# A change to a kernel

A Trainium2 kernel in Tile for eight cores. Each change is traced through the code before it is run; then its result is given, and at the end why.

## The inputs

From the reference program:

~~~python
kernel_name = 'mk_adj_resnorm_d2_adj_r2_6adcec'
_drawn_inputs = setup_float32
def setup_float32(seed: int=0):
    np.random.seed(seed)
    _w = jnp.asarray
    def _rec_inputs():
        import jax
        import jax.numpy as jnp
        _gk = jax.random.key(0)
        x = -0.0002928 + 1 * jax.random.normal(jax.random.fold_in(_gk, 1), (8192, 128), jnp.float32)
        _a = jax.random.bernoulli(jax.random.fold_in(_gk, 2), 0.000488281, (8192, 8192))
        _a = jnp.logical_or(_a, jnp.eye(8192, dtype=bool))
        _af = _a.astype(jnp.float32)
        _af = _af * jax.random.uniform(jax.random.fold_in(_gk, 3), (8192, 8192), jnp.float32, 0.05, 6.10351e-05)
        adj = _af
        return (x, adj)
    x, adj = _rec_inputs()
    def _L0_gnn_setup():
        import jax, jax.numpy as jnp
        import numpy as np
        N_NODES = 8192
        D_FEAT = 128
        key = jax.random.key(0)
        k1, k2, k3, k4 = jax.random.split(key, 4)
        X = jax.random.normal(k1, (N_NODES, D_FEAT), dtype=jnp.float32)
        A_hat = jax.random.uniform(k2, (N_NODES, N_NODES), dtype=jnp.float32) / N_NODES
        w = jax.random.uniform(k3, (N_NODES,), dtype=jnp.float32)
        W_agg = jax.random.normal(k4, (D_FEAT, D_FEAT), dtype=jnp.float32) / np.sqrt(D_FEAT)
        return {'X': X, 'A_hat': A_hat, 'w': w, 'W_agg': W_agg}
    _L0_gnn_all = _L0_gnn_setup()
    _L0_gnn_in = {k: v for k, v in _L0_gnn_all.items() if k in ('w', 'W_agg')}
    del _L0_gnn_all
    def _L1_gnn_setup():
        import jax, jax.numpy as jnp
        import numpy as np
        N = 8192
        F_IN = 128
        F_OUT = 128
        EPS = 0.0001
        key = jax.random.key(0)
        k1, k2, k3 = jax.random.split(key, 3)
        features = jax.random.normal(k1, (N, F_IN), dtype=jnp.float32)
        adj = jax.random.uniform(k2, (N, N), dtype=jnp.float32)
        limit = float(np.sqrt(6.0 / (F_IN + F_OUT)))
        weight = jax.random.uniform(k3, (F_IN, F_OUT), dtype=jnp.float32, minval=-limit, maxval=limit)
        return {'features': features, 'adj': adj, 'weight': weight}
    _L1_gnn_all = _L1_gnn_setup()
    _L1_gnn_in = {k: v for k, v in _L1_gnn_all.items() if k in ('weight',)}
    del _L1_gnn_all
    return {'x': x, 'adj': adj, 'L0_gnn_w': _L0_gnn_in['w'], 'L0_gnn_W_agg': _L0_gnn_in['W_agg'], 'L1_gnn_weight': _L1_gnn_in['weight']}
def setup_float32(seed=0):
    import zlib
    import numpy as np
    out = dict(_drawn_inputs(seed))
    spreads = {}
    factors = {}
    for name, (base, spread) in spreads.items():
        noise = np.random.default_rng([zlib.crc32(name.encode()), seed]).standard_normal(out[name].shape)
        drawn = base * np.exp(spread * noise) if base else spread * noise
        out[name] = jnp.asarray(drawn.astype(out[name].dtype))
    for name, factor in factors.items():
        out[name] = (out[name] * factor).astype(out[name].dtype)
    return out
def setup_inputs():
    return {k: jnp.asarray(v).astype(jnp.bfloat16) for k, v in setup_float32(0).items()}
~~~

## The kernel

This version passes the check below.

~~~python
from contextlib import ExitStack
import concourse.bass as bass
from concourse import mybir
from concourse.libnrt import PhysicalAddress, get_dma_mask_from_physical, logical_to_physical_core_id
F32 = mybir.dt.float32
BF16 = mybir.dt.bfloat16
ACTF = mybir.ActivationFunctionType
ALU = mybir.AluOpType
ENG = mybir.EngineType
NB = 4
NK = 8
NR = 8
P = 128
NSTAGE = 7
SPLIT = 48
XG = ((0, 2), (2, 5), (5, 8))
NG = len(XG)
NF = 2
ARRIVED = 3 * 16 + 4 * 8
def input_shard_spec():
    return {
        "adj": (("core_a", "core_b", "hbm"), None),
        "x": (("core_a", "core_b", "hbm"), None),
        "L0_gnn_w": (("core_a", "core_b", "hbm"),),
    }
class Plan:
    def __init__(self, ahead):
        self.tasks = {}
        self.ahead = ahead
    def add(self, name, eng, dur, deps=(), prio=0, lat=0.0, emit=None):
        self.tasks[name] = dict(eng=eng, dur=dur, deps=list(deps), prio=prio, lat=lat, emit=emit, n=len(self.tasks))
    def order(self):
        done, start, free = {}, {}, {}
        left = dict(self.tasks)
        while left:
            best = {}
            for name, t in left.items():
                if any(d not in done for d in t["deps"]):
                    continue
                ready = max([done[d] for d in t["deps"]], default=0.0)
                if t["eng"] == "dma" and t["prio"] and next(n for n in left if left[n]["eng"] == "dma" and left[n]["prio"]) != name:
                    continue
                best.setdefault(t["eng"], []).append((ready, name))
            pick = None
            for eng, c in best.items():
                f = free.get(eng, 0.0)
                s = max(f, min(r for r, _ in c))
                seen = s
                if eng in self.ahead:
                    urgent = [(left[n]["prio"], max(f, r)) for r, n in c if left[n]["prio"] <= 0 and r <= s + self.ahead[eng]]
                    if urgent:
                        seen = s = min(urgent)[1]
                    else:
                        seen = s + self.ahead[eng]
                name = min((n for r, n in c if r <= s), key=lambda n: (left[n]["prio"], left[n]["n"]))
                if pick is None or (seen, left[name]["n"]) < pick[:2]:
                    pick = (seen, left[name]["n"], name, s)
            name, s = pick[2:]
            t = left.pop(name)
            start[name] = s
            free[t["eng"]] = s + t["dur"]
            done[name] = s + t["dur"] + t["lat"]
        return sorted(start, key=lambda n: (start[n], self.tasks[n]["n"])), start
def kernel(tc, ins, outs):
    nc = tc.nc
    x, adj, wv, W0, W1 = (ins[k] for k in ("x", "adj", "L0_gnn_w", "L0_gnn_W_agg", "L1_gnn_weight"))
    out = outs[0]
    x_k = x[:, :].rearrange("(p e) d -> p (e d)", p=P, e=NK)
    w_k = wv[:].rearrange("(p e) -> p e", p=P, e=NK)
    a_k = adj[:, :].rearrange("(qq ii e) (r q c) -> e qq q ii r c", qq=4, ii=32, e=NK, r=NR, q=4, c=256)
    o_k = out[:, :].rearrange("(r p e) d -> p r e d", r=NR, p=P, e=NK)
    with ExitStack() as es:
        const = es.enter_context(tc.tile_pool(name="const", bufs=1))
        stage = es.enter_context(tc.tile_pool(name="stage", bufs=NSTAGE))
        work = es.enter_context(tc.tile_pool(name="work", bufs=2))
        ps0 = es.enter_context(tc.tile_pool(name="ps0", bufs=2, space=bass.MemoryType.PSUM))
        ps1 = es.enter_context(tc.tile_pool(name="ps1", bufs=1, space=bass.MemoryType.PSUM))
        psw = es.enter_context(tc.tile_pool(name="psw", bufs=2, space=bass.MemoryType.PSUM))
        Xs = const.tile([P, NR, NK, P], BF16, name="Xs")
        Xf = Xs[:].rearrange("p r e d -> p (r e d)")
        X1 = const.tile([P, NK, NR, P], BF16, name="X1")
        At = [const.tile([P, 32, 2, 4, 32], F32, name=f"At{b}") for b in range(NB)]
        w0 = const.tile([P, P], BF16, name="w0")
        w1 = const.tile([P, P], BF16, name="w1")
        w1l = const.tile([P, P], BF16, name="w1l")
        w1e = const.tile([P, P + 1], BF16, name="w1e")
        xo = const.tile([P, NK, P], BF16, name="xo")
        wl = const.tile([P, NK], BF16, name="wl")
        sg = const.tile([P, NK], F32, name="sg")
        sc = const.tile([P, NK], F32, name="sc")
        sel = const.tile([P, 1], F32, name="sel")
        eps = const.tile([P, 1], F32, name="eps")
        dmy = const.tile([P, 1], F32, name="dmy")
        wrm = const.tile([P, 4 * P], BF16, name="wrm")
        x1o = const.tile([P, NK, P], BF16, name="x1o")
        snd = [const.tile([P, P], BF16, name=f"snd{k}") for k in range(NK)]
        ones = const.tile([P, P], F32, name="ones")
        part = const.tile([P, 2, 4], F32, name="part")
        rows = const.tile([P, 4, 32], F32, name="rows")
        diag = const.tile([P, 32], F32, name="diag")
        inv = const.tile([P, P], F32, name="inv")
        xe = const.tile([P, P], F32, name="xe")
        hc = const.tile([P, P], BF16, name="hc")
        osd = [const.tile([P, 2, P], BF16, name=f"osd{b}") for b in range(NB)]
        yp = [const.tile([P, P], BF16, name=f"yp{n}") for n in range(2)]
        acc1 = [ps1.tile([P, 2, P], F32, name=f"acc1_{k}") for k in range(NB)]
        nc.vector.memset(eps[:], 1e-5)
        nc.vector.memset(wrm[:], 0.0)
        nc.gpsimd.memset(ones[:], 1.0)
        for y in yp:
            nc.gpsimd.memset(y[:], 1.0)
        for k in range(NK):
            nc.gpsimd.memset(snd[k][:, P - 1:P], 1.0)
        nc.gpsimd.iota(sel[:], pattern=[[0, 1]], base=-(P - 1), channel_multiplier=1, allow_small_or_imprecise_dtypes=True)
        cc = es.enter_context(tc.collective(
            replica_groups=[list(range(8))], shared_outs=[X1[:], Xs[:]], sems=2 * NK + 1 + NG))
        es.enter_context(tc.manual_schedule(engines={ENG.PE, ENG.DVE, ENG.Activation, ENG.Pool}))
        def consts():
            nc.scalar.activation(sg[:], wl[:], ACTF.Sigmoid)
            nc.scalar.activation(dmy[:], eps[:], ACTF.Abs_reciprocal_sqrt)
            nc.vector.tensor_scalar(sc[:], sg[:], -1.0, 2.0, op0=ALU.mult, op1=ALU.add)
        def late_consts():
            nc.gpsimd.dma_start(out=w1[:], in_=W1[:, :])
            nc.gpsimd.dma_start(out=w1l[:], in_=W1[P - 1:P, :].broadcast_to([P, P]))
            nc.gpsimd.tensor_sub(w1e[:, :P], w1[:], w1l[:])
            nc.gpsimd.tensor_scalar(w1e[:, P:], sel[:], 0.0, None, op0=ALU.is_equal)
            nc.gpsimd.iota(rows[:], pattern=[[-32, 4], [-1, 32]], base=0, channel_multiplier=1, allow_small_or_imprecise_dtypes=True)
            nc.gpsimd.tensor_scalar(rows[:], rows[:], 0.0, None, op0=ALU.is_equal)
            nc.gpsimd.tensor_add(rows[:, :2], rows[:, :2], rows[:, 2:])
            nc.gpsimd.tensor_add(diag[:], rows[:, 0], rows[:, 1])
        def moving(b):
            return At[b][:].rearrange("p t c a i -> p t (c a i)").bitcast(BF16).rearrange("p t (i two) -> p t i two", two=2)
        T = {}
        def everywhere(sends):
            for arm in tc.SwitchCoreId([ENG.Pool]):
                me = arm.logical % NR
                for slot, src, sem in sends:
                    sides = {}
                    for r in range(NR):
                        phys = logical_to_physical_core_id(arm.logical - me + r, arm.node_id_4)
                        pa = PhysicalAddress.from_phys(phys, node_id=arm.node_id_4)
                        mask = get_dma_mask_from_physical(arm.pa.phys, phys)
                        sides.setdefault(mask, []).append(bass.Dst(slot(me)) if r == me else bass.Dst(
                            slot(me), rid=pa.rid, pnc=pa.pnc, write_sem=sem.sem))
                    for mask in sorted(sides):
                        cc.remote_dma_fused([bass.RemoteDMATransfer(
                            srcs=[bass.Src(src)], dsts=sides[mask], dma_engine_mask=mask)])
        def gather_x():
            xf = xo[:].rearrange("p e d -> p (e d)")
            nc.sync.dma_start(out=xf, in_=x_k)
            everywhere([(lambda me, e0=e0, e1=e1: Xf[:, (me * NK + e0) * P:(me * NK + e1) * P],
                         xf[:, e0 * P:e1 * P], cc.sems[2 * NK + 1 + g]) for g, (e0, e1) in enumerate(XG)])
            for g, (e0, e1) in enumerate(XG):
                cc.wait_inc(cc.sems[2 * NK + 1 + g], ARRIVED, acquire=[Xs[:, :, e0:e1]])
            nc.gpsimd.dma_start(out=wl[:], in_=w_k)
            nc.gpsimd.dma_start(out=w0[:], in_=W0[:, :])
        def load_a(k, qq):
            st = T["st", k, qq] = stage.tile([P, NR, 256], BF16, name="st")
            for q in range(4):
                nc.sync.dma_start(out=st[32 * q:32 * q + 32], in_=a_k[k, qq, q])
        def transpose(k, qq, h):
            nc.vector.transpose(
                At[k // 2][:, 16 * h:16 * h + 16, k % 2, qq].rearrange("p (r b) i -> p r b i", b=NB),
                T["st", k, qq][:, 4 * h:4 * h + 4].rearrange("p r c -> p (r c)").bitcast(F32).rearrange(
                    "p (r jj b) -> p r b jj", r=4, b=NB))
        def l0(k, h, steps):
            if ("acc", k) not in T:
                T["acc", k] = ps0.tile([P, 8, 64], F32, name="acc0")
            acc = T["acc", k]
            Ab = moving(k // 2)
            c0 = (k % 2) * P + 64 * h
            for r, e in steps:
                nc.tensor.matmul(acc[:, h], Xs[:, r, e], Ab[:, r * 4 + e // 2, c0:c0 + 64, e % 2],
                                 start=(r == 0 and e == 0 and h == 0),
                                 stop=(r == NR - 1 and e == NK - 1), skip_group_check=True)
        def copy0(k):
            y = T["y", k] = work.tile([P, P], BF16, name="y0")
            nc.scalar.copy(y[:], T["acc", k][:, 0:2].rearrange("p h i -> p (h i)"))
        def mmz0(k):
            z = T["z", k] = psw.tile([P, 4 * P], F32, name="z")
            nc.tensor.matmul(z[:, :P], T["y", k][:], w0[:], start=True, stop=True)
        def relu0(k):
            t = T["t", k] = work.tile([P, P], F32, name="t0")
            nc.scalar.activation(t[:], T["z", k][:, :P], ACTF.Relu, scale=sg[:, k:k + 1])
        def stats(h, key, p0=0, p1=P):
            tag = str(key[0])
            st = work.tile([P, 6], F32, name=f"bs{tag}")
            mv = work.tile([P, 2], F32, name=f"mv{tag}")
            nc.vector.bn_stats(st[p0:p1], h[p0:p1])
            nc.vector.bn_aggr(mv[p0:p1], st[p0:p1])
            T[key] = [h, mv]
        def root(key, p0=0, p1=P):
            rs = work.tile([P, 1], F32, name=f"rs{key[0]}")
            nc.scalar.activation(rs[p0:p1], T[key][1][p0:p1, 1:2], ACTF.Abs_reciprocal_sqrt, bias=eps[p0:p1])
            T[key].append(rs)
        def normal(eng, dst, w, key, p0=0, p1=P):
            h, mv, rs = T[key]
            eng.tensor_scalar(dst, h[p0:p1, :w], mv[p0:p1, 0:1], rs[p0:p1], op0=ALU.subtract, op1=ALU.mult)
        def ln0(k):
            h_ = work.tile([P, P], F32, name="h0")
            nc.vector.scalar_tensor_tensor(h_[:], xo[:, k], sc[:, k:k + 1], T["t", k][:], op0=ALU.mult, op1=ALU.add)
            stats(h_, (0, k))
        def exch(k):
            h_, mv, rs = T[0, k]
            if k < NF:
                everywhere([(lambda me: X1[:, k, me], snd[k][:], cc.sems[k])])
                inc = ARRIVED
            else:
                inc = cc.remote_dma_broadcast_einops(X1[:, k], snd[k][:], remote_sem=cc.sems[k], repeat="R p d -> S p R d")
            nc.gpsimd.tensor_scalar(x1o[:, k], h_[:], mv[:, 0:1], rs[:], op0=ALU.subtract, op1=ALU.mult)
            if k == NK - 1:
                nc.gpsimd.tensor_scalar(xe[:], x1o[:, k], 1e-4, None, op0=ALU.add)
            cc.wait_inc(cc.sems[k], inc, acquire=[X1[:, k]])
        A = lambda n, h: (n, acc1[n][:, h])
        pieces = [(i, 0, P, A(i % 4, i // 4)) for i in range(NK - 1)]
        pieces += [(NK - 1, SPLIT, P, A(3, 1)), (NK - 1, 0, SPLIT, A(1, 0))]
        NI = len(pieces)
        started = set()
        def columns(n):
            _, p0, p1, _ = pieces[n]
            return [(a, a + 64) for a in (0, 64)] if p1 - p0 == P else [(p0, p1)]
        def l1(k, n, a, z):
            i, p0, p1, (bank, acc) = pieces[n]
            Ab = moving(i // 2)
            c0 = (i % 2) * P
            bank = (bank, n == NI - 1)
            for r in range(NR):
                nc.tensor.matmul(acc[:, a:z], X1[:, k, r], Ab[:, r * 4 + k // 2, c0 + a:c0 + z, k % 2],
                                 start=bank not in started, stop=k == NK - 1 and r == NR - 1, skip_group_check=True)
                started.add(bank)
        def rowsum(qq, h):
            st = T["st", NK - 1, qq][:, 4 * h:4 * h + 4]
            nc.scalar.activation(st, st, ACTF.Copy, accum_out=part[:, h, qq:qq + 1])
        def spread():
            nc.gpsimd.tensor_add(part[:, 0], part[:, 0], part[:, 1])
            nc.gpsimd.tensor_tensor(rows[:], diag[:].unsqueeze(1).to_broadcast([P, 4, 32]),
                                    part[:, 0].unsqueeze(2).to_broadcast([P, 4, 32]), op=ALU.mult)
        def total():
            T["sum"] = ps0.tile([P, 8, 64], F32, name="acc0")
            nc.tensor.matmul(T["sum"][:, 0:2].rearrange("p h i -> p (h i)"), ones[:],
                             rows[:].rearrange("p q i -> p (q i)"), start=True, stop=True)
        def invert():
            nc.vector.reciprocal(inv[:], T["sum"][:, 0:2].rearrange("p h i -> p (h i)"))
        def scale1(n):
            _, p0, p1, (_, acc) = pieces[n]
            y = T["y1", n] = yp[n - NI]
            nc.vector.tensor_tensor(y[:, p0:p1], acc[:, p0:p1], inv[:, p0:p1], op=ALU.mult)
        def last1(n):
            p1 = pieces[n][2]
            h_ = work.tile([P, P], F32, name="h1")
            nc.vector.scalar_tensor_tensor(h_[:p1], T["z1", n][:p1, :P], 0.0, xe[:p1], op0=ALU.max, op1=ALU.add)
            stats(h_, (1, n), 0, p1)
        def centre(n):
            p1 = pieces[n][2]
            h, mv = T[1, n][:2]
            nc.vector.tensor_scalar(hc[:p1], h[:p1], mv[:p1, 0:1], None, op0=ALU.subtract)
        def finish(n, dst):
            p1 = pieces[n][2]
            nc.vector.tensor_scalar(dst, hc[:p1], T[1, n][2][:p1], None, op0=ALU.mult)
        def copy1(n):
            _, p0, p1, (_, acc) = pieces[n]
            y = T["y1", n] = work.tile([P, P], BF16, name="y1")
            nc.scalar.copy(y[:, p0:p1], acc[:, p0:p1])
        def mmz1(n):
            z = T["z1", n] = psw.tile([P, 4 * P], F32, name="z")
            nc.tensor.matmul(z[:, :P + 1], T["y1", n][:], w1e[:], start=True, stop=True)
        def recip1(n):
            p0, p1 = 0, pieces[n][2]
            rr = T["rr", n] = work.tile([P, 1], F32, name="rr")
            nc.vector.reciprocal(rr[p0:p1], T["z1", n][p0:p1, P:P + 1])
        def relu1(n):
            p0, p1 = 0, pieces[n][2]
            t = T["t1", n] = work.tile([P, P], F32, name="t1")
            z, rr = T["z1", n], T["rr", n]
            nc.scalar.activation(t[p0:p1], z[p0:p1, :P], ACTF.Relu, scale=rr[p0:p1])
        def ln1(n):
            i, p0, p1 = pieces[n][0], 0, pieces[n][2]
            h_ = work.tile([P, P], F32, name="h1")
            nc.vector.scalar_tensor_tensor(h_[p0:p1], T["t1", n][p0:p1], 1e-4, x1o[p0:p1, i], op0=ALU.add, op1=ALU.add)
            stats(h_, (1, n), p0, p1)
        def store(n):
            i, p0, p1, _ = pieces[n]
            b, c = i // 2, i % 2
            if b < NB - 1:
                if c == 0:
                    return
                Ost = Xf[:, 2048 * b:2048 * b + 2048].rearrange("p (r c d) -> p r c d", r=NR, c=2)
                inc = cc.remote_dma_broadcast_einops(Ost, osd[b][:], remote_sem=cc.sems[NK + n], repeat="R p c d -> S p R c d")
                cc.wait_inc(cc.sems[NK + n], inc, acquire=[Ost])
                nc.sync.dma_start(out=o_k[:, :, 2 * b:2 * b + 2].rearrange("p r e d -> p r (e d)"),
                                  in_=Ost.rearrange("p r c d -> p r (c d)"))
                return
            Ost = Xf[:, 2048 * b:2048 * b + 2048].rearrange("p (r c d) -> p r c d", r=NR, c=2)
            mine = Ost[p0:p1, :, c]
            inc = cc.remote_dma_broadcast_einops(mine, osd[b][p0:p1, c], remote_sem=cc.sems[NK + n], repeat="R p d -> S p R d")
            cc.wait_inc(cc.sems[NK + n], inc, acquire=[mine])
            if c == 1:
                for a, z in ((p0, p0 + 32), (p0 + 32, p1)):
                    nc.sync.dma_start(out=o_k[a:z, :, 2 * b:2 * b + 2].rearrange("p r e d -> p r (e d)"),
                                      in_=Ost[a:z].rearrange("p r c d -> p r (c d)"))
        def warm(n):
            for _ in range(n):
                nc.tensor.matmul(acc1[3][:].rearrange("p a i -> p (a i)"), wrm[:, :P], wrm[:, :2 * P], start=True, stop=True)
        gather_x()
        warm(52)
        pl = Plan({"dve": 0.45, "pe": 0.05, "act": 1.0})
        halves = [(k, qq) for k in range(NK) for qq in range(4)]
        loads = [("A", n) for n in range(32)]
        small = {}
        pl.add("start", "dma", 1.15 + 0.76)
        for g, (e0, e1) in enumerate(XG):
            pl.add(("X", g), "p2p", (4.5 if g == 0 else 0.0) + 1.2 * (e1 - e0))
        pl.add("own", "own", 3.5)
        for g in range(NG):
            pl.add(("S", g), "dma", 0.2 * (XG[g][1] - XG[g][0]), ["own"])
        for ld in loads:
            deps = [("T", ld[1] - NSTAGE, 1)] if ld[0] == "A" and ld[1] >= NSTAGE else []
            for q in range(3):
                pl.add(ld + (q,), "dma", 0.397 + small.get(ld, 0), deps, prio=1)
            emit = lambda kq=halves[ld[1]]: load_a(*kq)
            pl.add(ld, "dma", 0.397 + small.get(ld, 0), deps, prio=1, lat=1.0)
            pl.add(("I",) + ld, "sp", 0.1, deps, emit=emit)
        pl.add("C", "dve", 0.1, [("X", NG - 1)], emit=consts)
        pl.add("W", "pool", 2.0, [("x", 3)], emit=late_consts)
        for n, (k, qq) in enumerate(halves):
            for h in range(2):
                pl.add(("T", n, h), "dve", 0.61, [("A", n)], prio=1, lat=0.12, emit=lambda k=k, qq=qq, h=h: transpose(k, qq, h))
        for k in range(NK):
            for h in range(2):
                td = [("T", 4 * k + 2 * h + a, c) for c in range(2) for a in range(2)]
                if k < 2:
                    for g, (e0, e1) in enumerate(XG):
                        steps = [(r, e) for r in range(NR) for e in range(e0, e1)]
                        pl.add(("M", k, h, g), "pe", 0.265 * (e1 - e0), td + [("X", g)], prio=1,
                               emit=lambda k=k, h=h, steps=steps: l0(k, h, steps))
                else:
                    for c in range(2):
                        steps = [(r, e) for r in range(4 * c, 4 * c + 4) for e in range(NK)]
                        pl.add(("M", k, h, c), "pe", 1.06, td[:2 * c + 2], prio=1,
                               emit=lambda k=k, h=h, steps=steps: l0(k, h, steps))
            md = [m for m in pl.tasks if m[0] == "M" and m[1] == k]
            pl.add(("c0", k), "act", 0.36, md, lat=0.18, emit=lambda k=k: copy0(k))
            pl.add(("z0", k), "pe", 0.07, [("c0", k)], lat=0.2, emit=lambda k=k: mmz0(k))
            pl.add(("r0", k), "act", 0.25, [("z0", k), "C"], lat=0.2, emit=lambda k=k: relu0(k))
            pl.add(("n0", k), "dve", 0.8, [("r0", k)], lat=0.2, prio=1, emit=lambda k=k: ln0(k))
            pl.add(("q0", k), "act", 0.19, [("n0", k)], lat=0.14, emit=lambda k=k: root((0, k)))
            pl.add(("e0", k), "dve", 0.26, [("q0", k)], lat=0.0, prio=0 if k < NF else 1, emit=lambda k=k: normal(nc.vector, snd[k][:, :P - 1], P - 1, (0, k)))
            pl.add(("x", k), "pool", 0.1, [("e0", k)], lat=1.4, emit=lambda k=k: exch(k))
            pl.add(("d", k), "dma", 0.23 if k < NF else 0.73, [("x", k)], lat=2.2 if k < NF else 0.55, prio=0)
            for n, (i, p0, p1, _) in enumerate(pieces):
                for a, z in columns(n):
                    pl.add(("L", k, n, a), "pe", max(0.204, 0.00414 * (z - a)), [("d", k)] + [("T", 4 * i + c, 1) for c in range(a // 32, (z + 31) // 32)],
                           prio=2 + n + k / 100, emit=lambda k=k, n=n, a=a, z=z: l1(k, n, a, z))
        for qq in range(4):
            for h in range(2):
                pl.add(("R", qq, h), "act", 1.45, [("T", 4 * NK - 4 + qq, h)], lat=0.1, prio=2, emit=lambda qq=qq, h=h: rowsum(qq, h))
        pl.add("rows", "pool", 0.7, [("R", qq, h) for qq in range(4) for h in range(2)], lat=0.1, emit=spread)
        pl.add("sum", "pe", 0.3, ["rows", ("c0", NK - 2)], lat=0.2, emit=total)
        pl.add("inv", "dve", 0.9, ["sum"], lat=0.1, emit=invert)
        for n, (i, p0, p1, _) in enumerate(pieces):
            cols, p0 = columns(n), 0
            dst = osd[i // 2][:p1, i % 2]
            zd = [("c1", n)] + ([("b1" if n < NI else "n1", n - 2)] if n >= 2 else [])
            ld = [("L", k, n, a) for k in range(NK) for a, _ in cols]
            if n < NI - 2:
                pl.add(("c1", n), "act", 0.36, ld, lat=0.18, emit=lambda n=n: copy1(n))
                pl.add(("z1", n), "pe", 0.07, zd, lat=0.1, emit=lambda n=n: mmz1(n))
                pl.add(("a1", n), "dve", 0.1, [("z1", n), "W"], lat=0.1, emit=lambda n=n: recip1(n))
                pl.add(("b1", n), "act", 0.25, [("a1", n)], lat=0.2, emit=lambda n=n: relu1(n))
                pl.add(("n1", n), "dve", 0.75, [("b1", n)], lat=0.2, emit=lambda n=n: ln1(n))
                pl.add(("q1", n), "act", 0.19, [("n1", n)], lat=0.14, emit=lambda n=n, p0=p0, p1=p1: root((1, n), p0, p1))
                pl.add(("e1", n), "dve", 0.26, [("q1", n)],
                       emit=lambda n=n, p0=p0, p1=p1, dst=dst: normal(nc.vector, dst, P, (1, n), p0, p1))
            else:
                pl.add(("c1", n), "dve", 0.2, ld + ["inv"], lat=0.18, emit=lambda n=n: scale1(n))
                pl.add(("z1", n), "pe", 0.07, zd, lat=0.2, emit=lambda n=n: mmz1(n))
                pl.add(("n1", n), "dve", 0.75, [("z1", n)], lat=0.12, emit=lambda n=n: last1(n))
                pl.add(("q1", n), "act", 0.19, [("n1", n)], lat=0.14, emit=lambda n=n, p0=p0, p1=p1: root((1, n), p0, p1))
                if n == NI - 1:
                    pl.add(("h1", n), "dve", 0.26, [("n1", n)], emit=lambda n=n: centre(n))
                    pl.add(("e1", n), "dve", 0.16, [("q1", n), ("h1", n)], emit=lambda n=n, dst=dst: finish(n, dst))
                else:
                    pl.add(("e1", n), "dve", 0.26, [("q1", n)],
                           emit=lambda n=n, p0=p0, p1=p1, dst=dst: normal(nc.vector, dst, P, (1, n), p0, p1))
            pl.add(("s", n), "pool", 0.1, [("e1", n)], lat=2.0, emit=lambda n=n: store(n))
        for t in ("c1", "z1", "n1", "q1", "h1", "e1"):
            pl.tasks[t, NI - 1]["prio"] = -1
        seq, start = pl.order()
        pe_free = None
        for name in seq:
            t = pl.tasks[name]
            if t["eng"] == "pe":
                if pe_free is not None and start[name] - pe_free > 1.0:
                    warm(int((start[name] - pe_free - 0.3) / 0.131))
                pe_free = start[name] + t["dur"]
            if pl.tasks[name]["emit"]:
                pl.tasks[name]["emit"]()
~~~

## The check

Each version is built for the chip and then run in the instruction-level simulator with its race detector on. The run must end, and the outputs must be finite and agree with the reference within bounds. A version can fail by a data race, a semaphore race, a deadlock, NaN or inf, wrong values, a read of memory that it has not written, or a refusal by the build. The simulator fills memory that was never written with NaN and refuses most reads of bytes that still belong to an earlier tile. Tile gives a tile its slot at its first write; tiles of one tag take their slots in the order in which the code first writes them, while other ready work may be reordered; a deadlock over slots is found when the kernel is built. The race detector takes semaphore waits and drains, with what follows from them, as order. Queue order serves between TensorE's matmuls and transposes, except in the row-tile case below; on another engine it does not order a compute instruction's write after an earlier compute instruction's read, whatever the distance. It also counts as data races, when nothing orders them, two engines on one PSUM bank and 32-partition quadrant, reads included; two matmuls from different row tiles of one tiling mode into one bank and quadrant; and two Pool instructions in which different Q7 cores both read or both write the same 16 partitions, the cores being counted from each operand's start partition. A wait on an engine's compute instruction covers its earlier compute instructions. Most reads of SBUF or PSUM bytes last written under another tensor's name are refused, padding included.

## Change 1, to the kernel above

~~~diff
--- before.py
+++ after.py
@@ -353,7 +353,7 @@
                            prio=2 + n + k / 100, emit=lambda k=k, n=n, a=a, z=z: l1(k, n, a, z))
         for qq in range(4):
             for h in range(2):
-                pl.add(("R", qq, h), "act", 1.45, [("T", 4 * NK - 4 + qq, h)], lat=0.1, prio=2, emit=lambda qq=qq, h=h: rowsum(qq, h))
+                pl.add(("R", qq, h), "act", 1.05, [("T", 4 * NK - 4 + qq, h)], lat=0.1, prio=0.5, emit=lambda qq=qq, h=h: rowsum(qq, h))
         pl.add("rows", "pool", 0.7, [("R", qq, h) for qq in range(4) for h in range(2)], lat=0.1, emit=spread)
         pl.add("sum", "pe", 0.3, ["rows", ("c0", NK - 2)], lat=0.2, emit=total)
         pl.add("inv", "dve", 0.9, ["sum"], lat=0.1, emit=invert)
@@ -363,12 +363,12 @@
             zd = [("c1", n)] + ([("b1" if n < NI else "n1", n - 2)] if n >= 2 else [])
             ld = [("L", k, n, a) for k in range(NK) for a, _ in cols]
             if n < NI - 2:
-                pl.add(("c1", n), "act", 0.36, ld, lat=0.18, emit=lambda n=n: copy1(n))
+                pl.add(("c1", n), "act", 0.36, ld, lat=0.18, prio=1, emit=lambda n=n: copy1(n))
                 pl.add(("z1", n), "pe", 0.07, zd, lat=0.1, emit=lambda n=n: mmz1(n))
                 pl.add(("a1", n), "dve", 0.1, [("z1", n), "W"], lat=0.1, emit=lambda n=n: recip1(n))
-                pl.add(("b1", n), "act", 0.25, [("a1", n)], lat=0.2, emit=lambda n=n: relu1(n))
+                pl.add(("b1", n), "act", 0.25, [("a1", n)], lat=0.2, prio=1, emit=lambda n=n: relu1(n))
                 pl.add(("n1", n), "dve", 0.75, [("b1", n)], lat=0.2, emit=lambda n=n: ln1(n))
-                pl.add(("q1", n), "act", 0.19, [("n1", n)], lat=0.14, emit=lambda n=n, p0=p0, p1=p1: root((1, n), p0, p1))
+                pl.add(("q1", n), "act", 0.19, [("n1", n)], lat=0.14, prio=1, emit=lambda n=n, p0=p0, p1=p1: root((1, n), p0, p1))
                 pl.add(("e1", n), "dve", 0.26, [("q1", n)],
                        emit=lambda n=n, p0=p0, p1=p1, dst=dst: normal(nc.vector, dst, P, (1, n), p0, p1))
             else:
@@ -385,6 +385,10 @@
             pl.add(("s", n), "pool", 0.1, [("e1", n)], lat=2.0, emit=lambda n=n: store(n))
         for t in ("c1", "z1", "n1", "q1", "h1", "e1"):
             pl.tasks[t, NI - 1]["prio"] = -1
+        for n in range(2, NI):
+            for t, last in (("c1", "z1"), ("b1", "n1"), ("n1", "e1")):
+                if (t, n) in pl.tasks:
+                    pl.tasks[t, n]["deps"].append((last, n - 2))
         seq, start = pl.order()
         pe_free = None
         for name in seq:
~~~

### Trace

1. The diff, hunk by hunk.
 - `("R", qq, h)`: planned duration 1.45 to 1.05, prio 2 to 0.5. `rowsum` reads and rewrites `st` of k=7 and writes `part`.
 - `("c1", n)`, `("b1", n)`, `("q1", n)` for n < NI-2 = 7: prio 0 to 1 on ACT. They touch tags `y1`, `t1`, `rs1` and banks `acc1`, `z`.
 - New loop, n = 2..8: `c1,n` after `z1,n-2`, `b1,n` after `n1,n-2`, `n1,n` after `e1,n-2`.
 No shape, semaphore, tag or instruction operand changes; only emission order does.

2. Can `order()` lack a candidate? NI = 9. First trip: `c1,2` after `z1,0`, `b1,2` after `n1,0`, `n1,2` after `e1,0`. Middle, n=5: predecessors from piece 3. Last, n=8: `c1,8` after `z1,6`, `n1,8` after `e1,6`; `b1,7` and `b1,8` do not exist, and `if (t, n) in pl.tasks` skips them. Every predecessor belongs to a smaller piece, and the old `zd` edges also point to n-2. The graph stays acyclic.

3. Emission sorts by start. A dependent starts no earlier than its predecessor's end, and durations are positive, so `T[...]` entries exist before use. `T["st",7,qq]` comes from `load_a`, ahead of `A` and `T`, on which R depends.

4. Does the earlier `rowsum` collide with the transpose? It rewrites `st[:, 4h:4h+4]` in place; its dep `("T", 28+qq, h)` is the reader of that same half. The other half is disjoint. No load follows A31, so no stage slot waits on it. The copy is BF16 to BF16, hence the values persist; `part[:, h, qq]` gets each of 8 columns once. The write after the DVE read is a dependency that Tile tracks.

5. Slots, two per `work` tag. `y1`: writer `c1,n`, old reader `z1,n-2`, now an edge. `t1`: writer `b1,n`, reader `n1,n-2`, an edge. `h1` and `mv1`: written in `n1,n`, last read by `e1,n-2`, an edge. `rs1`: `q1,n` follows `n1,n`, hence `e1,n-2`. `rr`: `a1,n` follows `z1,n`, which follows `b1,n-2`. For pieces 7 and 8, y comes from `yp` and needs no slot. `z` is covered by `zd`. Thus new writers follow old readers in emission; no slot cycle forms in layer 1.

6. Layer 0 tags: `c0`, `r0`, `q0` keep prio 0, which the ACT look-ahead calls urgent, above R at 0.5 as above R at 2. Pieces k and k-2 are roughly two groups of eight transposes apart. `total` takes the third `acc0` slot use, after `c0,6` by its dep; it follows all R, hence T31.

7. Do delayed `c1`s let a later matmul destroy an unread sum? Piece 8 restarts bank 1 half 0, where piece 1 lay, and no edge names `c1,1`. Its L prio is 10.0 upward, behind every other ready L. Planned PE work before `d,7` is about 34 us for M plus up to 30 us for L, against 51 us of loads, so PE carries a backlog of several microseconds past `d,7`. R totals 8.4 us from T28 on and should end near `d,7`, about 7 us after T31. `c1,1` then needs only its L and 0.36 us of ACT, and has no new edge. Piece 8 remains last; piece 5's sums in bank 1 are complete too, by the same prio. This closes by estimate.

8. `warm` writes `acc1[3]` with `start=True` wherever PE is planned idle over 1.0 us. Could the new edge `c1,7` after `z1,5` leave piece 7's sum exposed to zeros? A gap would have to fall after L of piece 7 and before `scale1(7)`. While L work of pieces 6 to 8 is queued PE has no such gap; `z1,5` needs `c1,5`, ready before the 2.6 us of piece 7. `inv` comes from `sum`, which shorter, more urgent R tend to bring earlier. A harmful gap is unlikely, though the full plan is not computed here.

9. PSUM between engines: `copy1` against L in the same bank is within one tensor, tracked by Tile, waiting on earlier emission only. Pool: `spread` keeps its operands from partition 0. Stores: `store(3)` sends both halves of `osd[1]`; `e1,2` precedes `e1,3` through tie order by index, and semaphores `NK + n` are untouched.

10. Forecast: no certain fault; the new edges mirror slot reuse. The riskiest access is piece 8's restart of bank 1 over piece 1's sum, held by `prio=2 + n + k / 100` and the PE backlog. A shifted plan giving wrong values is the residual risk; a pass is expected.

Verdict before the run: it passes the check (chance of passing: 80 in 100).

### Result

The version passed the check.

## Why change 1 passed

A near version deadlocked:

~~~text
concourse.bass_interp.DeadlockException: Deadlock detected!
Tile h1_7561 (needed by I-7562, InstTensorScalarPtr from kernel.py::279) is waiting for a slot of tag 'h1' (without tag= or offset=, a tile's tag is its name) of pool 'work' (bufs=2); all of that tag's slots are held by h1_7495, h1_7525.
If the tiles on a line above must be live at the same time, raise bufs= for their tag or give some of them another tag.
Core 0, ins I-7565, InstBNStats from kernel.py::189 deadlocked waiting for instruction I-7562, InstTensorScalarPtr from kernel.py::279 to complete in instruction I-7565
[cut]
~~~

From that version to this one:

~~~diff
--- before.py
+++ after.py
@@ -386,4 +386,8 @@
         for t in ("c1", "z1", "n1", "q1", "h1", "e1"):
             pl.tasks[t, NI - 1]["prio"] = -1
+        for n in range(2, NI):
+            for t, last in (("c1", "z1"), ("b1", "n1"), ("n1", "e1")):
+                if (t, n) in pl.tasks:
+                    pl.tasks[t, n]["deps"].append((last, n - 2))
         seq, start = pl.order()
         pe_free = None
~~~

The riskiest place is tag `h1` of pool `work`, with `bufs=2`. `ln1` or `last1` writes a new `h1` inside `n1,n`; the tile two pieces back is last read by `normal` in `e1,n-2`. Both run on DVE, and `manual_schedule` lists DVE, so its queue follows emission order. If `n1,n` is emitted before both `e1,n-2` and `e1,n-1`, while their two tiles hold both slots, the write waits for a slot that only a later instruction of the same queue can free.

The near version did that. Its message shows I-7562 waiting for `h1_7561` while `h1_7495` and `h1_7525` hold both slots, with `InstBNStats` I-7565 stuck behind it. It does not number the pieces, but line 279 is the write in `ln1`, and the only reader of such an `h1` tile outside its own `n1` is `normal` in its `e1`, on the same DVE queue; so the holders' `e1` had not run.

The line `("n1", "e1")`, added through `deps.append((last, n - 2))`, puts `e1,n-2` ahead of `n1,n` in the plan and so in emission. The rule comes from the message and the code: on an in-order queue, a tile's last reader must be emitted before the write that reuses its slot. The same loop orders `y1` by `("c1", "z1")` and `t1` by `("b1", "n1")`.

The kernel before the change had no such edge; its planned times alone kept the order, with `q1` at prio 0 and so urgent on ACT.

On a chip. No chip run of this version is shown, and a pass in the simulator leaves that open.

The trace in hindsight. The forecast was right. Step 5 decided it: "`h1` and `mv1`: written in `n1,n`, last read by `e1,n-2`, an edge" is exactly the edge that the near run lacked.

Step 6 is false in "`total` takes the third `acc0` slot use": eight `acc0` tiles come from `l0`, so `total` makes the ninth; its dep on `c0,6` still frees the right slot.

Step 9 is false in "`e1,2` precedes `e1,3` through tie order by index": the index decides only when both are ready, and no edge joins them; planned times give the order.

Step 1's "only emission order does" leaves out that `warm` takes its number of matmuls from planned start times, so that number can change too. Step 8 is too narrow in "A gap would have to fall after L of piece 7": piece 3's sum lies in `acc1[3]` as well, and a `warm` in any planned gap after either piece's first `L` and before its sum is read would wipe it.

Steps 7 and 8 rested on estimates of the plan. The pass settles, for this plan, the doubts about bank 1, `warm` and `osd[1]`. Step 10 ranked bank 1 above the `h1` slots.

To carry over. When priorities in a planned emission order change, check for each rotating tag that the last reader of the tile `bufs` uses back precedes the new writer by an explicit edge, above all when both sit on one manually ordered engine.
